# A change to a kernel

A Trainium2 kernel in raw Bass. Each change is traced through the code before it is run; then its result is given, and at the end why.

## The inputs

From the reference program:

~~~python
kernel_name = 'mk_recurrent_d2_jaxref_r8_f7e1cc'
~~~

The reference program's inputs, by name, type and shape:

~~~text
L0_attn_x: float32 [4, 256, 256]
L0_attn_Wq: float32 [256, 256]
L0_attn_Wk: float32 [256, 256]
L0_attn_Wv: float32 [256, 256]
L0_attn_Wo: float32 [256, 256]
L0_ffn_router_weight: float32 [16, 256]
L0_ffn_router_bias: float32 [16]
L0_ffn_gate_up_proj: float32 [16, 256, 512]
L0_ffn_gate_up_proj_bias: float32 [16, 512]
L0_ffn_down_proj: float32 [16, 256, 256]
L0_ffn_down_proj_bias: float32 [16, 256]
L1_attn_Wqk: float32 [256, 256]
L1_attn_bqk: float32 [256]
L1_attn_Wv: float32 [256, 256]
L1_attn_bv: float32 [256]
L1_attn_Wu: float32 [256, 256]
L1_attn_bu: float32 [256]
L1_attn_Wo: float32 [256, 256]
L1_attn_bo: float32 [256]
L1_attn_ln_g: float32 [256]
L1_attn_ln_b: float32 [256]
L1_ffn_router_w: float32 [256, 32]
L1_ffn_w_gate: float32 [32, 256, 96]
L1_ffn_w_up: float32 [32, 256, 96]
L1_ffn_w_down: float32 [32, 96, 256]
L1_ffn_ws_gate: float32 [256, 512]
L1_ffn_ws_up: float32 [256, 512]
L1_ffn_ws_down: float32 [512, 256]
~~~

## The kernel

This version passes the check below. Parts that the changes do not touch are left out, as marked.

~~~python
import concourse.bass as bass
from concourse import mybir
from contextlib import ExitStack
P = 128
D = 256
KD = D // P
TOK = 1024
NTT = TOK // P
TOPK = 4
HEADS, DH = 16, 16
BATCH, SEQ = 4, 256
HALF = 8
# ... lines 13 to 16 left out
LIMIT, ALPHA = 7.0, 1.702
EPS = 1e-5
PARTS = 2.0 ** 15
HALF_ROWS = P // 2
# ... lines 21 to 23 left out
NT0, NT1 = tiles_needed(E0, P), tiles_needed(E1, HALF_ROWS)
C_ID, C_IOTA, C_TOK, C_MASK, C_TRI, C_BD, C_PMOD, C_PART, C_HALF, C_END = (0, 128, 256, 264, 520, 648, 776, 777, 778, 779)
C_COS, C_SIN, C_ALL = C_END, C_END + 2 * SEQ, C_END + 4 * SEQ
def constants():
# ... lines 28 to 36 left out
    half = DH // 2
    freq = (np.float32(1.0) / np.float32(10000.0) ** (np.arange(half, dtype=np.float32) / np.float32(half))).astype(np.float32)
    ang = (np.arange(SEQ, dtype=np.float32)[None, :] * freq[np.arange(P) % half][:, None]).astype(np.float32)
    for w, scale in ((0, -np.float32(DH) ** -0.5), (1, np.float32(1.0))):
# ... lines 41 to 46 left out
def build_program(nc, x, consts, wqkv0, wo0, wr0, rb0, gub0, dnb0, gu0, dn0,
# ... lines 48 to 51 left out
    with ctx:
        def sb(name, shape, dt=f32):
            return ctx.enter_context(nc.sbuf_tensor(name, shape, dt))
        def sem(name):
            return ctx.enter_context(nc.semaphore(name))
# ... lines 57 to 62 stand in the diff
        tokid = cst[:, C_TOK:C_TOK + NTT]
        bdiag = cst[:, C_BD:C_BD + P]
# ... lines 65 to 67 left out
        maskz = cst[:, C_MASK:C_MASK + 2 * P]
# ... lines 69 to 72 left out
        ones_e = sb("ones_e", [P, E1])
        big = sb("experts", [P, E0 * KD * 2 * F0 + E0 * KD * D])
# ... lines 75 to 102 left out
        heads_qk = [big[:, at:at + 4096].rearrange("p (w q t) -> p w q t", w=2, q=4) for at in (4096, 8192)]
# ... lines 104 to 111 left out
        xg = til[:, 0:1024].rearrange("p (s n) -> p s n", s=4)
        xgT = til[:, 1024:1536].rearrange("p (s k t) -> p s k t", s=2, k=KD)
        gbuf = til[:, 1536:2048].rearrange("p (s n) -> p s n", s=2)
        ubuf = til[:, 2048:2560].rearrange("p (s n) -> p s n", s=2)
        sig = til[:, 2560:3072].rearrange("p (s n) -> p s n", s=2)
        hT = til[:, 3584:4096].rearrange("p (s k t) -> p s k t", s=2, k=KD)
# ... lines 118 to 121 left out
        hT1 = til[0:F1, 3584:4096].rearrange("p (s c t) -> p s c t", s=2, c=2)
        xn_free = xn[:, :, :].rearrange("p t n -> p (t n)")
# ... lines 124 to 129 stand in the diff
        shs = til[:, 2048:3072].rearrange("p (s t) -> p s t", s=2)
        a1T = til[:, 3072:3584].rearrange("p (s k t) -> p s k t", s=2, k=KD)
        fbuf = til[:, 3584:4096].rearrange("p (s n) -> p s n", s=2)
        fsig = til[:, 512:1536].rearrange("p (s n) -> p s n", s=4)
        rou = sb("rou", [P, 3584])
        ohs = [a.bitcast(bf16) for a in (big[:, 15360:15616], rou[:, 0:512])]
        sl4 = rou[:, 512:1536]
        amat = rou[:, 1536:3584].bitcast(fp16).rearrange("p (i h n j) -> p i h n j", i=NTT, h=2, j=2)
        bmat = til[:, 2048:3072].bitcast(fp16).rearrange("p (i h n j) -> p i h n j", i=NTT, h=2, j=2)
        eqt = til[:, 3072:4096].bitcast(fp16).rearrange("p (i h n j) -> p i h n j", i=NTT, h=2, j=2)
# ... lines 140 to 145 stand in the diff
        wt_parts = big[:, 15616:16128].bitcast(bf16).rearrange("p (t g u e) -> p t g u e", t=NTT, g=4, u=2)
        ident_bf = big[:, 16128:16192].bitcast(bf16)
        wt_turned = rou[:, 0:512].bitcast(bf16)
        wt_prod = rou[:, 512:1024].rearrange("p (t k e) -> p t k e", t=NTT, k=TOPK)
        wt_full, wt_rest = (rou[:, at:at + P].rearrange("p (t e) -> p t e", t=NTT) for at in (1024, 1152))
# ... lines 151 to 175 left out
        selc = sb("selc", [96, NT0], bf16)
        bcol = sb("bcol", [P, 4, NT0])
# ... lines 178 to 180 left out
        wtile = sb("wtile", [P, NT1])
        stk = sb("stk", [P, 2, 2, SEQ])
        ost = stk[:, 0, :, 0:P]
        wbs = [a.bitcast(fp16)
# ... lines 185 to 191 stand in the diff
        psf = ps[:, :, :].rearrange("p b n -> p (b n)")
        s_x = [sem(f"x_in{h}") for h in range(2)]
# ... lines 194 to 205 left out
        class Layer:
            def __init__(self, n):
# ... lines 208 to 213 left out
                self.xn_stored = sem(f"xn_stored{n}")
                self.xT_done = sem(f"xnT_done{n}")
# ... lines 216 to 222 left out
                self.wexp_out = sem(f"top_exps{n}")
# ... lines 224 to 228 left out
                self.lists = sem(f"lists_owners_weights{n}")
                self.xg_full = [sem(f"gathered{n}_{j}") for j in range(4)]
                self.xgT_done = sem(f"gathered_turned{n}")
                self.xgT_ready = sem(f"xgT_ready{n}")
# ... lines 233 to 247 left out
                self.h_ready = sem(f"hidden_ready{n}")
                self.y_done = sem(f"down_done{n}")
                self.y_ready = sem(f"weighted_ready{n}")
# ... lines 251 to 255 left out
        L = [Layer(0), Layer(1)]
# ... lines 257 to 284 left out
        def run_tiles(s, stages):
            def slot4(work):
                return lambda t, j: work(t, t % 4)
            run_steps(s.NT, 4, [(lag, every, slot4(work)) for lag, every, work in stages])
        def run_double_tiles(stages):
            run_steps(NT1 // 2, NT1 // 2, stages)
        def run_pairs(stages):
            run_steps(BATCH * HEADS // 2, BATCH * HEADS // 2, stages)
        def logits_bank(s, p):
            return (2, 3, 4, 4)[p] if s.n else (2, 3, 6, 7)[p]
        def pairs(s, i):
            return wbs[i][:, 0:12 * s.NT].rearrange("p (h n j) -> p h n j", h=2, j=2)
        def narrow_bank(s, i):
            return 5 + i % 2 if s.n else 4 + i % 2
        MIXED = (("up", 0), ("up", 1), ("keys", 0), ("up", 2), ("keys", 1), ("queries", 0), ("up", 3), ("keys", 2),
                 ("queries", 1), ("up", 4), ("keys", 3), ("queries", 2), ("up", 5), ("queries", 3))
        def place_head(eng, half, n):
            q, r, f = n // 8, n // 2 % 4, n % 2
# ... lines 303 to 308 stand in the diff
        @block.sync
        def _(sp):
# ... lines 311 to 328 left out
            def store_xn(s):
                for i in range(NTT):
                    sp.wait_ge(s.xn_ready, i + 1)
                    sp.dma_start(xn_dram[s.n][i * P:(i + 1) * P, :], xn[:, i, :]).then_inc(s.xn_stored, 16)
# ... lines 333 to 336 left out
            def tile_weight(t):
                if t == 0:
                    sp.wait_ge(L[0].lists, 2)
# ... lines 340 to 345 left out
            def store_tiles(s):
                rows = ys_dram[s.n].rearrange("(t p) d -> t p d", p=P)
                def store(t, j):
                    sp.wait_ge(s.y_ready, t + 1)
                    sp.dma_start(rows[t], ybuf[:, j, :]).then_inc(s.y_stored[j], 16)
                def place_heads(half, k):
                    if k == 0:
                        sp.wait_ge(s_rope, NTT // 2 * (half + 1))
# ... lines 354 to 373 left out
            sp.wait_ge(L[0].y_done, NT0)
# ... lines 375 to 403 left out
        def _(po):
# ... lines 405 to 433 left out
            def rotate(i):
                at = slice(i % 2 * P, (i % 2 + 1) * P)
# ... lines 436 to 468 left out
            po.tensor_scalar(iota_t[:, :, :], iota[:, 0:P // 2].unsqueeze(2).broadcast_to([P, P // 2, 2]), float(P), None, ALU.mult).then_inc(s_tab, 1)
# ... lines 470 to 485 left out
        def _(ac):
# ... lines 487 to 489 left out
            def turned(s, i):
                ac.wait_ge(s.xT_done, i + 1)
                ac.activation(s.xnT[:, :, i * P:(i + 1) * P],
                              ps[:, i % 2, 0:D].rearrange("p (k t) -> p k t", k=KD), ACT.Copy).then_inc(s.xnT_ready, 1)
            def narrow(s, i):
                ac.wait_ge(s.nar_done, i + 1)
                to = v_rows[:, i, :] if s.n == 0 else u1r[:, i, :]
                ac.activation(to, ps[:, narrow_bank(s, i), 0:D], ACT.Copy).then_inc(s.nar_read, 1)
            def wide(s, i):
                ac.wait_ge(s.wide_done, i + 1)
                if s.n == 0:
                    ac.activation(qkT[:, i // 4, i % 4 // 2, i % 2, :], ps[:, 4 + i % 4, :], ACT.Copy).then_inc(s.wide_read, 1)
# ... lines 502 to 504 left out
            def top_exp(s):
                ac.wait_ge(s.lg_read, NTT // 2 + 1)
                ac.activation(wraw[:, :, :], wraw[:, :, :], ACT.Exp).then_inc(s.wexp_out, 1)
            def turn_and_project(s):
                if s.n == 0:
                    for i in range(NTT):
# ... lines 511 to 514 left out
                        ac.dma_start(xn_dram[0][i * P:(i + 1) * P, :], xn[:, i, :]).then_inc(s.xn_stored, 16)
# ... lines 516 to 528 left out
                for upto in columns:
                    for i in upto:
                        ac.wait_ge(s.eq_ready, i + 1)
                        ac.activation(bmat[:, i, :, 0:s.NT, :], eqt[:, i, :, 0:s.NT, :], ACT.Copy, scale=tokid[:, i:i + 1]).then_inc(s.b_ready, 1)
                    if copied == s.n + 1 and s.n == 1:
                        top_exp(s)
                    wide(s, copied)
# ... lines 536 to 542 stand in the diff
                if i % 4 == 0:
                    ac.wait_ge(s_vst, (2, 8)[i // 4])
                ac.activation(vst[:, i, :, 0:DH], v_rows[:, i, :].rearrange("p (h d) -> p h d", d=DH), ACT.Copy).then_inc(s_vst, 1)
            def tiles(s):
                def turn(t, j):
                    ac.wait_ge(s.xgT_done, t + 1)
                    if t >= 2:
                        ac.wait_ge(s.gu_done, t - 1)
                    ac.activation(xgT[:, j % 2, :, :], ps[:, j % 2, 0:D].rearrange("p (k t) -> p k t", k=KD), ACT.Copy)\
                      .then_inc(s.xgT_ready, 1)
                def turn_two(p, j):
                    ac.wait_ge(s.xgT_done, 2 * p + 2)
                    if p >= 2:
                        ac.wait_ge(s.gu_done, 2 * p - 2)
                    ac.activation(xgT1[:, p % 2, :, :, :], ps[:, p % 2, :].rearrange("p (c k t) -> p c k t", c=2, k=KD), ACT.Copy)\
# ... lines 558 to 564 stand in the diff
                    if p >= 2:
                        ac.wait_ge(s.h_ready, p - 1)
                    ac.activation(sig1[:, p % 2, :, 0:F1], ps[:, 2 + p % 2, 0:4 * F1].rearrange("p (c n) -> p c n", c=2)[:, :, 0:F1], ACT.Silu)\
                      .then_inc(s.sig_ready, 1)
                def copy_down(p, j):
                    t = 2 * p + 1
                    if p == 0:
                        ac.wait_ge(s_w1, 256)
                        ac.wait_ge(s.lists, 2)
                        ac.wait_ge(s_wo, BATCH)
                    if p == 1:
                        ac.wait_ge(s.xT_done, NTT)
# ... lines 577 to 581 left out
                    ac.activation(dn_second[t % 4], dn1_sb[:, bass.ds(e * D, D)], ACT.Copy).then_inc(s.dn_copied_act, 1)
                def weigh_two(p, j):
                    for t in (2 * p, 2 * p + 1):
                        weigh(t, t % 4)
                def weigh(t, j):
                    ac.wait_ge(s.y_done, t + 1 if s.n == 0 else t // 2 * 2 + 2)
                    if t >= 4:
                        ac.wait_ge(s.y_stored[j], (t - j) * 4)
                    if t == 0:
                        ac.wait_ge(s.lists, 3)
                    y = ps[:, 6 + t % 2, 0:D] if s.n == 0 else ps[:, 6 + t // 2 % 2, t % 2 * D:(t % 2 + 1) * D]
                    ac.activation(ybuf[:, j, :], y, ACT.Copy, scale=wtile[:, t:t + 1])\
# ... lines 594 to 601 stand in the diff
                        if k == 0:
                            ac.wait_ge(s_rope, NTT // 2 * (half + 1))
                        if 3 * k + 2 < 32:
                            place_head(ac, half, 3 * k + 2)
                def bias_rows(t, j):
                    if t == 14:
                        ac.wait_ge(s.rank_done, 4 + NTT)
                        ac.activation(wt_turned, ps[:, 4, :].bitcast(bf16), ACT.Copy).then_inc(s.wexp_out, 1)
                    if t in (17, 19, 21, 23):
                        b = (t - 17) // 2
                        ac.wait_ge(s.rank_done, 5 + NTT + b)
                        ac.activation(fsum2[:, 2 * b:2 * b + 2, :], ps[:, 5 - b % 2, :].rearrange("p (t n) -> p t n", t=2), ACT.Copy)\
                          .then_inc(s.wexp_out, 1)
                def row_silu(i, j):
                    ac.wait_ge(s_z, i * 3 + 3)
                    vu = rows1[:, 1:3, i, :]
                    ac.activation(vu, vu, ACT.Silu).then_inc(s_e, 1)
                if s.n == 1:
                    ac.wait_ge(s.xn_stored, 16 * NTT)
                def last_wide(t, j):
# ... lines 622 to 641 stand in the diff
                    ac.wait_ge(s_pv, p // 2 - 1)
                ac.activation(prT[2 * p % 8 + 1], ps[:, 5, 0:3 * P], ACT.Copy).then_inc(s_pTa, 1)
            def attended(n, j):
# ... lines 645 to 647 left out
                ac.activation(otb[:, n % 2 * SEQ:(n % 2 + 1) * SEQ], ps[:, 6, n % 2 * SEQ:(n % 2 + 1) * SEQ], ACT.Copy).then_inc(s_otr, 1)
            def turned0(n, j):
                ac.wait_ge(s_oT, n + 1)
                ac.activation(oTs[:, n % 2, :], ps[:, 7, 0:SEQ], ACT.Copy).then_inc(s_oTr, 1)
            def gate_tanh(b, j):
                ac.wait_ge(s_sum, b + 1)
# ... lines 654 to 661 stand in the diff
            tiles(L[1])
            ac.wait_ge(s_z, 3 * NTT)
            for b in range(BATCH):
                ac.activation(qexp[:, 2 * b:2 * b + 2, :], q1r[:, 2 * b:2 * b + 2, :], ACT.Exp).then_inc(s_qe, 1)
            def shared(n):
# ... lines 667 to 669 left out
                ac.activation(shs[:, n % 2, :], ps[:, n % 2, :], ACT.Silu).then_inc(s_shsig, 1)
            for what, n in MIXED:
                if what == "up":
# ... lines 673 to 690 left out
            for i in range(NTT):
# ... lines 692 to 699 left out
                ac.activation(fsig[:, i % 4, :], f1r[:, i, :], ACT.Silu).then_inc(L[1].fsig_ready, 1)
        @block.tensor
        def _(pe):
            now = [pe.alloc_register(f"expert_now{j}") for j in range(4)]
            before = [pe.alloc_register(f"expert_before{j}") for j in range(4)]
            def turn(s, i):
# ... lines 706 to 710 left out
                mm.then_inc(s.xT_done, 1)
# ... lines 712 to 842 left out
            def tiles(s):
                pe.wait_ge(s.lists, 2)
# ... lines 845 to 848 left out
                def experts(g, j):
# ... lines 850 to 857 left out
                def turn_two(p, j):
                    if p >= 2:
                        pe.wait_ge(s.xgT_ready, p - 1)
# ... lines 861 to 866 left out
                def up_two(p, j):
                    if p >= 2:
                        pe.wait_ge(s.h_ready, p - 1)
                    pe.wait_ge(s.xgT_ready, p + 1)
                    w = 2 * F1
                    for c in range(2):
                        t = 2 * p + c
                        at = slice(c * w, (c + 1) * w)
# ... lines 875 to 882 left out
                def turn_h_two(p, j):
                    if p == 0:
                        pe.wait_ge(s.wide_read, NTT)
                    pe.wait_ge(s.h_ready, p + 1)
# ... lines 887 to 891 left out
                def down_two(p, j):
                    if p >= 2:
                        pe.wait_ge(s.y_ready, 2 * p - 2)
                    if p == 1:
                        pe.wait_ge(s.lists, 3)
                    pe.wait_ge(s.hT_ready, p + 1)
                    for c in range(2):
                        t = 2 * p + c
                        at = slice(c * D, (c + 1) * D)
                        pe.wait_ge((s.dn_copied, s.dn_copied_act)[c], p + 1)
                        e = expert(t)
                        pe.matmul(ps[0:HALF_ROWS, 6 + p % 2, at], hT1[:, p % 2, c, 0:HALF_ROWS], dn[0:F1, bass.ds(e * D, D)],
                                  start=True, stop=True)
                        mm = pe.matmul(ps[HALF_ROWS:P, 6 + p % 2, at], hT1[:, p % 2, c, HALF_ROWS:P], dn_second[t % 4],
                                       start=True, stop=True)
                        mm.then_inc(s.y_done, 1)
                def turn(t, j):
                    pe.wait_ge(s.xg_full[j], (t + (4 - j)) * 4)
                    if t >= 2:
                        pe.wait_ge(s.xgT_ready, t - 1)
                    for k in range(KD):
                        mm = pe.transpose(ps[:, j % 2, k * P:(k + 1) * P], xg[:, j, k * P:(k + 1) * P], ident)
                    mm.then_inc(s.xgT_done, 1)
                def up(t, j):
                    if t >= 2:
                        pe.wait_ge(s.u_ready, t - 1)
                    b0, w = 2 + j % 2, 2 * s.F
                    pe.wait_ge(s.xgT_ready, t + 1)
                    pe.wait_ge(s.w_full[j], (t + (4 - j)) * 4)
                    for m in range(4):
                        for k in range(KD):
                            mm = pe.matmul(ps[:, b0, m * P:(m + 1) * P], gw[:, j, k * w + m * P:k * w + (m + 1) * P],
                                           xgT[:, j % 2, k, :], start=(k == 0), stop=(k == KD - 1))
                    mm.then_inc(s.gu_done, 1)
                def down(t, j):
                    if t == 0:
                        pe.wait_ge(s.wide_read, NTT)
                    if t >= 2:
                        pe.wait_ge(s.y_ready, t - 1)
                    if t == 1:
                        pe.wait_ge(s.lists, 3)
                    if t == 0:
                        pe.wait_ge(s_dn0, 80)
                    pe.wait_ge(s.h_ready, t + 1)
                    e = pe.snap((now if j == 0 else before)[j], min_val=0, max_val=s.E - 1)
                    for k in range(s.KF):
                        mm = pe.matmul(ps[:, 6 + j % 2, 0:D], hT[0:s.FP, j % 2, k, :],
                                       dn[0:s.FP, bass.ds(e * (s.KF * D) + k * D, D)],
                                       start=(k == 0), stop=(k == s.KF - 1))
                    mm.then_inc(s.y_done, 1)
                def bias_rows(t, j):
                    if t == 14:
# ... lines 944 to 947 left out
                    if t in (17, 19, 21, 23):
# ... lines 949 to 951 left out
                        pe.wait_ge(s.wexp_out, 2 + max(b - 1, 0))
# ... lines 953 to 956 left out
                def weights(t, j):
                    for i in (((0, 1, 2), (3, 4), (5, 6, 7), ()), (range(NTT), (), (), ()))[s.n][t] if t < 4 else ():
                        place_weights(s, i)
                def begin(t, j):
                    if t == 0:
                        wide(s, NTT - 1)
                    if t == 1 and s.n == 0:
                        pe.wait_ge(s.wide_read, 6)
                        pe.wait_ge(s_bsp, 1)
                        for m in range(4):
                            mm = pe.matmul(ps[:, 5, m * NT0:(m + 1) * NT0], gub_bf[:, m * P:(m + 1) * P], selc[:, :], start=True, stop=True)
# ... lines 968 to 982 stand in the diff
                    pe.wait_ge(s_heads[1], 16 * 32)
# ... lines 984 to 993 stand in the diff
            def dense(n, bank):
# ... lines 995 to 1001 left out
            def turn_probs(p, j):
                for h in (2 * p, 2 * p + 1):
                    pe.wait_ge(s_exp, h + 1)
# ... lines 1005 to 1011 stand in the diff
                    pe.wait_ge(L[0].y_ready, NT0)
# ... lines 1013 to 1019 left out
                for tt in range(2):
                    for r in range(4):
                        o = ps[32 * r:32 * r + 32, 6, n % 2 * SEQ + tt * P:(n % 2 + 1) * SEQ]
# ... lines 1023 to 1036 left out
            def turn_rows(m, j):
# ... lines 1038 to 1041 left out
            def project0(tt):
                def work(b, j):
                    if tt == 0:
                        pe.wait_ge(s_oTr, b * 2 + 2)
                    for k in range(KD):
                        mm = pe.matmul(ps[:, 7, tt * D:(tt + 1) * D], oTs[:, k, tt * P:(tt + 1) * P], wo0_sb[:, k, :],
                                       start=(k == 0), stop=(k == KD - 1))
                    if tt == 1:
                        mm.then_inc(s_wo, 1)
                return work
            def rows_ahead(turns, routers):
                def work(n, j):
                    if 0 in turns:
                        pe.wait_ge(s_mx, 4 * BATCH * HEADS // 2)
                    for i in turns:
                        turn(L[1], i)
# ... lines 1058 to 1064 stand in the diff
            route(L[1])
            tiles(L[1])
# ... lines 1067 to 1084 left out
            def keys_values(b):
                if b == 0:
                    pe.wait_ge(L[1].y_ready, NT1)
# ... lines 1088 to 1139 left out
        def _(ve):
# ... lines 1141 to 1146 left out
            def variances(s, h):
                ve.wait_ge(s_x[h], 16)
                for i in range(4 * h, 4 * h + 4):
                    ins = ve.bn_stats(bnst[:, i, :], xr[:, i, :])
                link(ins)
                for i in range(4 * h, 4 * h + 4):
                    ins = ve.bn_aggr(mv[:, i, :], bnst[:, i, :])
# ... lines 1154 to 1161 left out
            def picks(s, p):
                E = s.E
# ... lines 1164 to 1174 left out
                for i in (2 * p, 2 * p + 1):
                    ins = ve.max(top[:, i, :], lg[:, i, :])
                link(ins)
                for i in (2 * p, 2 * p + 1):
                    ins = ve.max_index(topi[:, i, :], top[:, i, :], lg[:, i, :])
# ... lines 1180 to 1194 left out
            def route(s):
                E, NT = s.E, s.NT
# ... lines 1197 to 1219 left out
                for i in range(NTT):
                    ve.tensor_tensor(eqt[:, i, :, 0:NT, :], iota_t[:, 0:NT, :].unsqueeze(1).broadcast_to([P, 2, NT, 2]),
                                     tile16[:, i, :, :].unsqueeze(2).broadcast_to([P, 2, NT, 2]), ALU.is_equal).then_inc(s.eq_ready, 1)
# ... lines 1223 to 1227 left out
                ve.tensor_scalar(slotu[s.n][:, :], slotf[:, :], 63.5, None, ALU.add).then_inc(s_dve, 1)
# ... lines 1229 to 1231 left out
                ve.scalar_tensor_tensor(out=gidx[:, 0:NT], in0=ps[:, 2, 0:NT], scalar=-1.0, in1=wtile[:, 0:NT], op0=ALU.add, op1=ALU.add)\
                  .then_inc(s.lists, 1)
                ve.wait_ge(s.rank_done, 3)
                ins = ve.tensor_copy(texi[:, :], ps[:, 3, 384:384 + P])
                if s.n == 0:
                    ins = ve.tensor_scalar(selc[:, :], ps[0:96, 3, 384:384 + NT], pmod[0:96, :], None, ALU.is_equal)
                ins.then_inc(s.lists, 1)
                if s.n == 0:
                    bias_parts()
                ve.wait_ge(s.wexp_out, 1)
# ... lines 1242 to 1261 left out
            def bias_weights(t, j):
# ... lines 1263 to 1277 left out
            def weights(s):
                NT = s.NT
                def weight_columns(i):
                    for h in range(2):
                        ins = ve.tensor_tensor(pairs(s, i)[:, h, :, :].rearrange("p (a t) j -> p a t j", a=3),
                                               eqt[:, i, h, 0:NT, :].unsqueeze(1).broadcast_to([P, 3, NT, 2]),
                                               wq[:, i, h, :, :].unsqueeze(2).broadcast_to([P, 3, NT, 2]), ALU.mult)
                    ins.then_inc(s.ab_ready, 1)
                def work(t, j):
                    for i in ((range(6), (6, 7), ()), (range(NTT), (), ()))[s.n][t] if t < 3 else ():
                        weight_columns(i)
# ... lines 1289 to 1296 stand in the diff
                    if t == 0:
                        ve.wait_ge(s.bcol_done, 1)
                        picked = ps[:, 5, 0:4 * NT0].rearrange("p (m t) -> p m t", m=4)
                        ve.tensor_copy(bcol[:, 0:2, :], picked[:, 0:2, :])
                        link(ve.tensor_scalar(bcol[:, 2:4, :], picked[:, 2:4, :], 1.0, None, ALU.add))
                def gate(t, j):
                    ve.wait_ge(s.gu_done, t + 1)
                    gu = ps[:, 2 + j % 2, :].rearrange("p (m t) -> p m t", m=4)
                    g2, u2 = (a[:, j % 2, :].rearrange("p (m t) -> p m t", m=2) for a in (gbuf, ubuf))
                    ve.tensor_scalar(g2[:, 0, :], gu[:, 0, :], bcol[:, 0, t:t + 1], LIMIT, ALU.add, ALU.min)
                    ve.tensor_scalar(g2[:, 1, :], gu[:, 1, :], bcol[:, 1, t:t + 1], LIMIT, ALU.add, ALU.min).then_inc(s.g_ready, 1)
                    ve.tensor_scalar(u2[:, 0, :], gu[:, 2, :], bcol[:, 2, t:t + 1], LIMIT + 1.0, ALU.add, ALU.min)
                    ve.tensor_scalar(u2[:, 1, :], gu[:, 3, :], bcol[:, 3, t:t + 1], LIMIT + 1.0, ALU.add, ALU.min).then_inc(s.u_ready, 1)
                    ve.wait_ge(s.u_ready, t + 1)
                    ve.scalar_tensor_tensor(out=ubuf[:, j % 2, :], in0=ubuf[:, j % 2, :], scalar=1.0 - LIMIT, in1=gbuf[:, j % 2, :],
                                            op0=ALU.max, op1=ALU.mult).then_inc(s.h1_ready, 1)
                    ve.wait_ge(s.h1_ready, t + 1)
# ... lines 1314 to 1321 stand in the diff
                        ve.wait_ge(s.hT_done, p - 1)
                    ve.tensor_tensor(rows_h[:, p % 2, :, 0:F], sig1[:, p % 2, :, 0:F],
                                     ps[:, 2 + p % 2, 0:4 * F].rearrange("p (c n) -> p c n", c=2)[:, :, F:2 * F], ALU.mult).then_inc(s.h_ready, 1)
                def copy_gate_up(p, j):
                    if p == 0:
                        ve.wait_ge(s_w1, 256)
                        ve.wait_ge(s.lists, 2)
                        ve.wait_ge(s.xT_done, NTT)
                        ve.wait_ge(s.xn_stored, 16 * NTT)
                    if p % 2 == 0:
                        ve.load(second[p // 2 % 2], texi[0:1, HALF_ROWS + 2 * p:HALF_ROWS + 2 * p + 4])
                    for t in (2 * p, 2 * p + 1):
# ... lines 1334 to 1336 left out
                        ve.tensor_copy(gu_second[t % 4], gu1_sb[:, bass.ds(e * (KD * 2 * F), KD * 2 * F)]).then_inc(s.gu_copied, 1)
# ... lines 1338 to 1343 left out
                def turned_two(p, j):
# ... lines 1345 to 1347 left out
                    ve.tensor_copy(hT1[:, p % 2, :, :], ps[0:F, 4 + p % 2, 0:2 * P].rearrange("p (c t) -> p c t", c=2)).then_inc(s.hT_ready, 1)
                def row_bias(w):
                    def work(i, j):
                        if i == 0 and w == 0:
                            ve.wait_ge(s_small1, 48)
                            ve.wait_ge(s.wide_read, NTT)
                            ve.wait_ge(s.nar_read, NTT)
                        row = rows1[:, w, i, :]
                        ve.tensor_tensor(row, row, b768_sb[:, w * D:(w + 1) * D], ALU.add).then_inc(s_z, 1)
                    return work
                def row_shift(i, j):
# ... lines 1359 to 1361 left out
                    ve.tensor_tensor(shift1[i // 4][:, i % 4, :], u1r[:, i, :], lnb_sb[:, :], ALU.mult).then_inc(s_rows, 1)
                def row_gain(i, j):
# ... lines 1364 to 1370 stand in the diff
                                      (4, 3, row_shift), (5, 3, row_gain)])
            link(ve.memset(ones_e[:, :], 1.0))
# ... lines 1373 to 1378 left out
            ve.tensor_copy(tri_bf[:, :], cst[:, C_TRI:C_TRI + P]).then_inc(s_cbf, 1)
            route(L[0])
# ... lines 1381 to 1393 stand in the diff
                    ve.wait_ge(s_pv, p // 2 - 1)
                ve.tensor_copy(prT[2 * p % 8], ps[:, 4, 0:3 * P]).then_inc(s_pTr, 1)
            def scale_rows(n, j):
# ... lines 1397 to 1400 left out
                ve.tensor_tensor(ost.rearrange("p t (h d) -> p t h d", d=DH), o[:, :, :, 0:DH],
                                 rec[:, :, :].unsqueeze(3).broadcast_to([P, 2, HALF, DH]), ALU.mult).then_inc(s_on, 1)
            def row_sums(b, j):
                for c in range(4):
                    ve.wait_ge(s_four[c], 32 * (b + 1))
                rows = slice(2 * b, 2 * b + 2)
                ve.tensor_tensor(fsum[:, rows, :], fsum[:, rows, :], fsum2[:, rows, :], ALU.add).then_inc(s_sum, 1)
            def gate0(b, j):
                ve.wait_ge(s_fe, b + 1)
                ve.scalar_tensor_tensor(out=fsil, in0=ftanh, scalar=1.0, in1=fsum[:, 2 * b:2 * b + 2, :], op0=ALU.add, op1=ALU.mult).then_inc(s_sil, 1)
            def residual(b, j):
                ve.wait_ge(s_sil, b + 1)
                ve.wait_ge(s_wo, b + 1)
                ve.scalar_tensor_tensor(out=fsil, in0=fsil, scalar=0.5, in1=ps[:, 7, :].rearrange("p (t n) -> p t n", t=2),
                                        op0=ALU.mult, op1=ALU.mult).then_inc(s_s, 1)
            def add_residual(b, j):
                ve.wait_ge(s_s, b + 1)
                rows = xr[:, bass.ds(b * 2, 2), :]
                ve.tensor_tensor(rows, rows, fsil, ALU.add).then_inc(s_x1, 1)
            def row_stats(b, j):
                ve.wait_ge(s_x1, b + 1)
                for tt in range(2):
                    ve.bn_stats(bnst[:, bass.ds(b * 2 + tt, 1), :].rearrange("p o n -> p (o n)"),
                                xr[:, bass.ds(b * 2 + tt, 1), :].rearrange("p o n -> p (o n)")).then_inc(s_x1n, 1)
            def row_moments(n):
                t0, t1 = EARLY_ROWS[n]
                ve.wait_ge(s_x1n, t1)
                for i in range(t0, t1):
                    ins = ve.bn_aggr(mv[:, i, :], bnst[:, i, :])
                link(ins)
                ve.tensor_scalar(sd[:, t0:t1], mv[:, t0:t1, 1], EPS, None, ALU.add).then_inc(L[1].ve_ready, 1)
            def rows_ahead(n):
                t0, t1 = EARLY_ROWS[n]
                ve.wait_ge(L[1].sd_ready, n + 1)
                for i in range(t0, t1):
                    ve.tensor_scalar(xn[:, i, :], xr[:, i, :], mv[:, i, 0:1], rstd[:, i:i + 1], ALU.subtract, ALU.mult)\
# ... lines 1437 to 1443 stand in the diff
                       (34, ONCE, lambda n, j: rows_ahead(1)),
                       (36, ONCE, lambda n, j: choices(L[1], 0)), (36, ONCE, lambda n, j: gate0(BATCH - 1, j)),
                       (36, ONCE, lambda n, j: picks(L[1], 1))])
# ... lines 1447 to 1451 left out
            def elu(b):
                two = slice(2 * b, 2 * b + 2)
                ve.wait_ge(s_qe, b + 1)
                link(ve.tensor_scalar(qexp[:, two, :], qexp[:, two, :], 1.0, -1.0, ALU.min, ALU.add))
                ve.scalar_tensor_tensor(out=q1r[:, two, :], in0=q1r[:, two, :], scalar=0.0, in1=qexp[:, two, :],
                                        op0=ALU.max, op1=ALU.add).then_inc(s_row1, 1)
            def shared(n):
                ve.wait_ge(s_shsig, n + 1)
                ve.tensor_tensor(shg[:, n // 4, n % 4, :], shs[:, n % 2, :], ps[:, 2 + n % 2, :], ALU.mult).then_inc(s_shr, 1)
            def combine(i):
# ... lines 1462 to 1464 left out
                ve.tensor_tensor(f1r[:, i, :], four[:, 0, :], four[:, 1, :], ALU.add).then_inc(s_f1, 1)
            elu(0)
            elu(1)
            for what, n in MIXED:
# ... lines 1469 to 1474 left out
                elif what == "keys":
# ... lines 1476 to 1478 left out
                    ve.tensor_tensor(kvb[:, n % 2, :, :], ps[:, 6 + n % 2, 0:D].rearrange("p (g n) -> p g n", g=2),
                                     bdiag.unsqueeze(1).broadcast_to([P, 2, P]), ALU.mult).then_inc(s_kvr, 1)
                else:
                    ve.wait_ge(s_a1, n + 1)
                    for tt in range(2):
                        ins = ve.bn_stats(bnst[:, 2 * n + tt, :], a1r[:, 2 * n + tt, :])
                    if n == BATCH - 1:
                        link(ins)
            for i in range(NTT):
                ins = ve.bn_aggr(mv[:, i, :], bnst[:, i, :])
            link(ins)
            ve.tensor_scalar(sd[:, :], mv[:, :, 1], EPS, None, ALU.add).then_inc(L[1].ve_ready, 1)
# ... lines 1491 to 1494 left out
            def mark(ins):
                chain[0] += 1
                ins.then_inc(s_dve, 1)
# ... lines 1498 to 1502 left out
                done["scale", i] = mark(ve.tensor_tensor(a1r[:, i, :], a1r[:, i, :], u1r[:, i, :], ALU.mult))
            def affine_shift(i):
                ve.wait_ge(s_dve, done["scale", i])
                ve.tensor_tensor(a1r[:, i, :], a1r[:, i, :], shift1[i // 4][:, i % 4, :], ALU.add).then_inc(s_a1n, 1)
            def finish_bias(i):
                ve.wait_ge(s_wo1, i + 1)
                ve.tensor_tensor(fbuf[:, i % 2, :], ps[:, i % 2, 0:D], bo1_sb, ALU.add).then_inc(s_s1, 1)
# ... lines 1510 to 1535 left out
def kernel(**inputs):
# ... lines 1537 to 1540 left out
    def rows(w):
        return np.ascontiguousarray(w.reshape(-1, P, w.shape[-1]).transpose(1, 0, 2))
    def experts(w):
# ... lines 1544 to 1577 left out
~~~

## The check

Each version is built for the chip and then run in the instruction-level simulator with its race detector on. The run must end, and the outputs must be finite and agree with the reference within bounds. A version can fail by a data race, a semaphore race, a deadlock, NaN or inf, wrong values, a read of memory that it has not written, or a refusal by the build. The simulator fills memory that was never written with NaN and refuses most reads of bytes that still belong to an earlier tile.

## Change 1, to the kernel above

~~~diff
--- before.py
+++ after.py
@@ -57,6 +57,7 @@
         xn_dram = [nc.dram_tensor(f"xn_rows{n}", (TOK, D), f32, kind="Internal").ap() for n in (0, 1)]
         ys_dram = [nc.dram_tensor(f"sorted_rows{n}", (nt * P, D), f32, kind="Internal").ap()
                    for n, nt in ((0, NT0), (1, NT1))]
+        EARLY = 8
         cst = sb("cst", [P, C_END])
         ident = cst[:, C_ID:C_ID + P]
         iota = cst[:, C_IOTA:C_IOTA + P]
@@ -124,6 +125,7 @@
         gu_second = [xn_free[:, n * 384:(n + 1) * 384] for n in range(4)]
         dn_second = [wo0_sb[0:F1, n, :] for n in range(2)] + [xn_free[0:F1, 1536 + n * D:1536 + (n + 1) * D] for n in range(2)]
         pr = [til[:, 384 * n:384 * (n + 1)] for n in range(6)]
+        pr_early = [xn_free[:, 384 * n:384 * (n + 1)] for n in range(4)]
         prT = [til[:, 384 * n:384 * (n + 1)] for n in range(6, 9)] + [big[:, 14336 + 384 * n:14336 + 384 * (n + 1)] for n in range(5)]
         otb = til[:, 3584:4096]
         shg = big[:, 6144:10240].rearrange("p (h m t) -> p h m t", h=2, m=4)
@@ -140,6 +142,7 @@
         fsum = rou[:, 0:2048].rearrange("p (t n) -> p t n", t=NTT)
         fsum2 = big[:, 12288:14336].rearrange("p (t n) -> p t n", t=NTT)
         fours = [(rou, big)[n // 2][:, n % 2 * 1024:(n % 2 + 1) * 1024].rearrange("p (k n) -> p k n", k=TOPK) for n in range(4)]
+        pr_early = [rou[:, 2048 + 384 * n:2048 + 384 * (n + 1)] for n in range(4)] + pr_early
         ftanh, fsil, oTs = (rou[:, at:at + 512].rearrange("p (t n) -> p t n", t=2) for at in (2048, 2560, 3072))
         rtmp = rou[:, 3072:3584].rearrange("p (f w t) -> p f w t", f=2, w=2)
         bias_f = big[:, 4096:4864]
@@ -185,7 +188,7 @@
                for a in [rou[:, 384 * n:384 * (n + 1)] for n in range(4)] + [til[:, 4096:4480], til[:, 4480:4864]]
                + [stk[:, n, :, :].rearrange("p w t -> p (w t)")[:, 0:384] for n in range(2)]]
         shift1 = (rou[:, 2048:3072].rearrange("p (t n) -> p t n", t=4), stk.rearrange("p a w t -> p (a w) t"))
-        mxs = sb("mxs", [P, 6, 2])
+        mxs = sb("mxs", [P, EARLY + 6, 2])
         ahead = sb("tables_ahead", [P, 1])
         rec = sb("rec", [P, 2, HALF])
         ps = ctx.enter_context(nc.psum_tensor("ps", [P, 8, 512], f32))
@@ -303,6 +306,17 @@
             head = HALF * (4 * q + r)
             eng.dma_start(heads_qk[half][32 * r + HALF * f:32 * r + HALF * (f + 1), :, q, :],
                           qkT[head:head + HALF, half, f, :, :]).then_inc(s_heads[half], 16)
+        def probs_of(h):
+            return pr_early[h] if h < EARLY else pr[(h - EARLY) % len(pr)]
+        def min_of(h):
+            return mxs[:, h if h < EARLY else EARLY + (h - EARLY) % len(pr), :]
+        def scores_of(h, tt):
+            if h >= EARLY:
+                return ps[:, h % 4, (slice(0, P), slice(P, 3 * P))[tt]]
+            if tt == 0:
+                return ps[:, 4 + h % 4 // 2, h // 4 * 2 * P + h % 2 * P:h // 4 * 2 * P + (h % 2 + 1) * P]
+            return ps[:, (0, 1, 6, 7)[h % 4], D:2 * D]
+        EARLY_TILES = (36, 37, 38, 39, 41, 42, 43, 44)
         EARLY_ROWS = ((0, 4), (4, 6), (6, 8))
         ONCE = BATCH * HEADS // 2
         block = ctx.enter_context(nc.Block())
@@ -536,7 +550,7 @@
                     copied += 1
                 if s.n == 0:
                     top_exp(s)
-                ac.activation(ahead[:, :], ones_e[:, 0:1], (ACT.Sigmoid, ACT.Silu)[s.n])
+                ac.activation(ahead[:, :], ones_e[:, 0:1], (ACT.Tanh, ACT.Silu)[s.n])
                 for i in range(copied, NTT - 1):
                     wide(s, i)
             def value_columns(i):
@@ -558,7 +572,7 @@
                       .then_inc(s.xgT_ready, 1)
                 def gate(t, j):
                     ac.wait_ge(s.g_ready, t + 1)
-                    ac.activation(sig[:, j % 2, 0:s.F], gbuf[:, j % 2, :], ACT.Sigmoid, scale=ALPHA)\
+                    ac.activation(sig[:, j % 2, 0:s.F], gbuf[:, j % 2, :], ACT.Tanh, scale=ALPHA / 2)\
                       .then_inc(s.sig_ready, 1)
                 def gate_two(p, j):
                     ac.wait_ge(s.gu_done, 2 * p + 2)
@@ -594,8 +608,6 @@
                       .then_inc(s.y_ready, 1)
                     if s.n == 0 and (34 <= t < 38 or t >= NT0 - 4):
                         value_columns(t - 34 if t < 38 else t - (NT0 - 8))
-                    if s.n == 0 and t == NT0 - 3:
-                        ac.activation(ahead[:, :], ones_e[:, 0:1], ACT.Exp)
                 def place_heads(t, j):
                     if 15 <= t < 26 or 27 <= t < 38:
                         half, k = t // 27, t - (15, 27)[t // 27]
@@ -622,20 +634,22 @@
                     if t == 0:
                         wide(s, NTT - 1)
                 if s.n == 0:
-                    run_tiles(s, [(0, 1, turn), (0, 1, last_wide), (4, 1, weigh), (1, 1, gate), (1, 1, place_heads), (2, 1, bias_rows)])
+                    run_tiles(s, [(0, 1, turn), (0, 1, last_wide), (4, 1, weigh), (1, 1, gate), (1, 1, place_heads), (2, 1, bias_rows), (2, 1, early_probs)])
                 else:
                     run_double_tiles([(0, 1, turn_two), (0, 1, last_wide), (1, 1, copy_down), (1, 1, gate_two), (2, 1, weigh_two), (3, 3, row_silu)])
+            def head_probs(h):
+                ac.wait_ge(s_mx, h * 2 + 2)
+                for tt, cols in ((0, slice(0, P)), (1, slice(P, 3 * P))):
+                    ins = ac.activation(probs_of(h)[:, cols], probs_of(h)[:, cols], ACT.Exp,
+                                        bias=min_of(h)[:, tt:tt + 1], scale=-1.0)
+                ins.then_inc(s_exp, 1)
+            def early_probs(t, j):
+                if t in EARLY_TILES:
+                    head_probs(EARLY_TILES.index(t))
             turn_and_project(L[0])
             tiles(L[0])
-            def probs(half):
-                def work(p, j):
-                    h = 2 * p + half
-                    ac.wait_ge(s_mx, h * 2 + 2)
-                    for tt, cols in ((0, slice(0, P)), (1, slice(P, 3 * P))):
-                        ins = ac.activation(pr[h % len(pr)][:, cols], pr[h % len(pr)][:, cols], ACT.Exp,
-                                            bias=mxs[:, h % len(pr), tt:tt + 1], scale=-1.0)
-                    ins.then_inc(s_exp, 1)
-                return work
+            def probs(half, first=6):
+                return lambda p, j: head_probs(2 * p + half) if p >= first else None
             def probs_turned_act(p, j):
                 ac.wait_ge(s_pT, 2 * p + 2)
                 if p >= 4:
@@ -654,8 +668,10 @@
                 ac.activation(ftanh, fsum[:, 2 * b:2 * b + 2, :], ACT.Tanh, scale=0.5).then_inc(s_fe, 1)
             def turned_rows(*tiles):
                 return lambda n, j: [turned(L[1], i) for i in tiles]
-            run_pairs([(13, 8, lambda b, j: gate_tanh(b, j) if b < BATCH - 1 else None), (1, 1, probs(1)), (2, 1, probs_turned_act),
-                       (8, 4, turned0), (0, 1, probs(0)), (4, 2, attended),
+            run_pairs([(13, 8, lambda b, j: gate_tanh(b, j) if b < BATCH - 1 else None), (1, 1, probs(1)),
+                       (3, ONCE, lambda n, j: head_probs(9)), (4, ONCE, lambda n, j: head_probs(11)), (2, 1, probs_turned_act),
+                       (8, 4, turned0), (0, 1, probs(0)), (2, ONCE, lambda n, j: head_probs(8)), (3, ONCE, lambda n, j: head_probs(10)),
+                       (4, 2, attended),
                        (33, ONCE, turned_rows(0, 1)), (34, ONCE, turned_rows(2, 3)), (34, ONCE, lambda n, j: gate_tanh(BATCH - 1, j)),
                        (37, ONCE, turned_rows(4, 5))])
             turn_and_project(L[1])
@@ -968,15 +984,17 @@
                         mm.then_inc(s.bcol_done, 1)
                 if s.n == 0:
                     def first_heads(t, j):
-                        if t == NT0 - 1:
-                            scores(0, 0)
-                    run_tiles(s, [(1, 1, up), (0, 1, turn), (0, 4, experts), (0, 1, begin), (1, 1, weights), (1, 1, bias_rows), (3, 1, first_heads), (3, 1, down)])
+                        if t in EARLY_TILES[0::4]:
+                            scores(EARLY_TILES.index(t) // 4, 0)
+                    run_tiles(s, [(1, 1, up), (0, 1, turn), (0, 4, experts), (0, 1, begin), (1, 1, weights), (1, 1, bias_rows), (0, 1, first_heads), (3, 1, down)])
                 else:
                     run_double_tiles([(0, 1, turn_two), (0, 1, begin), (2, 1, turn_h_two), (0, 2, experts_of_four), (1, 1, up_two), (1, 1, weights),
                                       (2, 1, down_two)])
             def scores(n, j):
                 if n == 0:
                     pe.wait_ge(s_heads[0], 16 * 32)
+                    pe.wait_ge(L[0].wexp_out, 2 + BATCH)
+                if n == EARLY // 4:
                     pe.wait_ge(L[0].xgT_ready, NT0)
                     pe.wait_ge(L[0].u_ready, NT0)
                 if n == 8:
@@ -984,10 +1002,10 @@
                 if n >= 1:
                     pe.wait_ge(s_mx, 8 * n)
                 at = n // 4 % 2 * SEQ
-                for tt, cols in ((0, slice(0, P)), (1, slice(P, 3 * P))):
+                for tt in range(2):
                     for r in range(4):
                         rows = slice(32 * r, 32 * r + DH)
-                        mm = pe.matmul(ps[:, r, cols], heads_qk[n // 8][rows, 0, n % 4, at + tt * P:at + (tt + 1) * P],
+                        mm = pe.matmul(scores_of(4 * n + r, tt), heads_qk[n // 8][rows, 0, n % 4, at + tt * P:at + (tt + 1) * P],
                                        heads_qk[n // 8][rows, 1, n % 4, at:at + (tt + 1) * P], start=True, stop=True)
                         if tt == 1:
                             mm.then_inc(s_sc, 1)
@@ -1005,7 +1023,7 @@
                     if p >= 1:
                         pe.wait_ge((s_pTr, s_pTa)[h % 2], p)
                     for n in range(3):
-                        mm = pe.transpose(ps[:, 4 + h % 2, n * P:(n + 1) * P], pr[h % len(pr)][:, n * P:(n + 1) * P], ident)
+                        mm = pe.transpose(ps[:, 4 + h % 2, n * P:(n + 1) * P], probs_of(h)[:, n * P:(n + 1) * P], ident)
                     mm.then_inc(s_pT, 1)
             def attend(n, j):
                 if n == 0:
@@ -1058,7 +1076,7 @@
                     for i in routers:
                         router(L[1], i)
                 return work
-            run_pairs([(0, 2, lambda n, j: scores(n, j) if n >= 1 else None), (2, 1, turn_probs), (8, 4, turn_rows),
+            run_pairs([(2, ONCE, lambda n, j: scores(2, j)), (0, 2, lambda n, j: scores(n, j) if n >= 3 else None), (2, 1, turn_probs), (8, 4, turn_rows),
                        (13, 8, project0(0)), (13, 8, project0(1)), (7, 4, turn_back), (4, 2, attend),
                        (33, ONCE, rows_ahead((0, 1), ())), (34, ONCE, rows_ahead((2, 3), ())), (35, ONCE, rows_ahead((), (0, 1))),
                        (36, ONCE, rows_ahead((), (2, 3))), (37, ONCE, rows_ahead((4, 5), (4, 5)))])
@@ -1289,8 +1307,25 @@
                     if t == (3, 2)[s.n]:
                         ve.wait_ge(s.rank_done, 3 + NTT)
                         link(ve.tensor_reduce(wtile[:, 0:NT], ps[:, 7, D:D + 3 * NT].rearrange("p (a t) -> p t a", a=3), AX.X, ALU.add))
-                        ve.tensor_scalar(wtile[:, 0:NT], wtile[:, 0:NT], 1.0 / PARTS, None, ALU.mult).then_inc(s.lists, 1)
+                        ve.tensor_scalar(wtile[:, 0:NT], wtile[:, 0:NT], (0.5, 1.0)[s.n] / PARTS, None, ALU.mult).then_inc(s.lists, 1)
                 return work
+            def head_smallest(h):
+                ve.wait_ge(s_sc, h + 1)
+                if h >= EARLY + len(pr):
+                    ve.wait_ge(s_pT, h - len(pr) + 1)
+                for tt, cols in ((0, slice(0, P)), (1, slice(P, 3 * P))):
+                    ve.tensor_tensor_reduce(out=probs_of(h)[:, cols], in0=scores_of(h, tt), in1=maskz[:, (1 - tt) * P:2 * P],
+                                            scale=1.0, scalar=3.0e38, op0=ALU.add, op1=ALU.min,
+                                            accum_out=min_of(h)[:, tt:tt + 1]).then_inc(s_mx, 1)
+            def early_smallest(t, j):
+                if t in EARLY_TILES:
+                    h = EARLY_TILES.index(t)
+                    if h == 0:
+                        ve.wait_ge(s_rope, NTT)
+                    if h == 4:
+                        ve.wait_ge(L[0].xn_stored, 16 * NTT)
+                        ve.wait_ge(L[0].xT_done, NTT)
+                    head_smallest(h)
             def tiles(s):
                 F = s.F
                 def bias_columns(t, j):
@@ -1314,8 +1349,8 @@
                     ve.wait_ge(s.sig_ready, t + 1)
                     if t >= 2:
                         ve.wait_ge(s.y_done, t - 1)
-                    ve.tensor_tensor(hT[:, j % 2, :, :], ubuf[:, j % 2, :].rearrange("p (m t) -> p m t", m=2),
-                                     sig[:, j % 2, :].rearrange("p (m t) -> p m t", m=2), ALU.mult).then_inc(s.h_ready, 1)
+                    ve.scalar_tensor_tensor(out=hT[:, j % 2, :, :], in0=sig[:, j % 2, :].rearrange("p (m t) -> p m t", m=2), scalar=1.0,
+                                            in1=ubuf[:, j % 2, :].rearrange("p (m t) -> p m t", m=2), op0=ALU.add, op1=ALU.mult).then_inc(s.h_ready, 1)
                 def gate_two(p, j):
                     ve.wait_ge(s.sig_ready, p + 1)
                     if p >= 2:
@@ -1364,7 +1399,7 @@
                     ve.wait_ge(s_rows, 2 * i + 1)
                     ve.tensor_tensor(u1r[:, i, :], u1r[:, i, :], lng_sb, ALU.mult).then_inc(s_rows, 1)
                 if s.n == 0:
-                    run_tiles(s, [(1, 1, bias_columns), (1, 1, gate), (0, 1, weights(s)), (0, 1, bias_weights)])
+                    run_tiles(s, [(1, 1, bias_columns), (1, 1, early_smallest), (1, 1, gate), (0, 1, weights(s)), (0, 1, bias_weights)])
                 else:
                     run_double_tiles([(2, 1, turned_two), (0, 1, copy_gate_up), (0, 1, weights(s)), (1, 1, gate_two), (1, 1, copy_down),
                                       (1, 3, row_bias(0)), (1, 3, row_bias(1)), (2, 3, row_bias(2)),
@@ -1381,13 +1416,7 @@
             tiles(L[0])
             def smallest(p, j):
                 for h in (2 * p, 2 * p + 1):
-                    ve.wait_ge(s_sc, h + 1)
-                    if h >= len(pr):
-                        ve.wait_ge(s_pT, h - len(pr) + 1)
-                    for tt, cols in ((0, slice(0, P)), (1, slice(P, 3 * P))):
-                        ve.tensor_tensor_reduce(out=pr[h % len(pr)][:, cols], in0=ps[:, h % 4, cols], in1=maskz[:, (1 - tt) * P:2 * P],
-                                                scale=1.0, scalar=3.0e38, op0=ALU.add, op1=ALU.min,
-                                                accum_out=mxs[:, h % len(pr), tt:tt + 1]).then_inc(s_mx, 1)
+                    head_smallest(h)
             def probs_turned(p, j):
                 ve.wait_ge(s_pT, 2 * p + 1)
                 if p >= 4:
@@ -1437,7 +1466,8 @@
                       .then_inc(L[1].xn_ready, 1)
             def first(work):
                 return lambda b, j: work(b, j) if b < BATCH - 1 else None
-            run_pairs([(0, 1, smallest), (2, 1, probs_turned), (13, 8, first(gate0)), (17, 8, row_stats), (13, 8, residual), (15, 8, add_residual),
+            run_pairs([(2, ONCE, lambda n, j: smallest(4, j)), (3, ONCE, lambda n, j: smallest(5, j)),
+                       (0, 1, lambda p, j: smallest(p, j) if p >= 6 else None), (2, 1, probs_turned), (13, 8, first(gate0)), (17, 8, row_stats), (13, 8, residual), (15, 8, add_residual),
                        (7, 4, scale_rows), (12, 8, first(row_sums)),
                        (30, ONCE, lambda n, j: row_moments(0)), (32, ONCE, lambda n, j: rows_ahead(0)),
                        (33, ONCE, lambda n, j: row_moments(1)), (33, ONCE, lambda n, j: row_sums(BATCH - 1, j)),
~~~

### Trace

1. Inventory of the hunks.
- `EARLY = 8`; `pr_early` ends as four blocks in `rou[:, 2048:3584]` (heads 0-3) plus four in `xn_free[:, 0:1536]` (heads 4-7).
- `mxs` grows from 6 to 14 pairs, 64 bytes per partition.
- `scores_of`: early heads use banks 4/5 for `tt` 0, and columns 256:512 of banks 0, 1, 6, 7 for `tt` 1.
- ScalarE: Sigmoid becomes Tanh at `ALPHA / 2`; `early_probs` at lag 2; the Exp preload is removed; heads 8-11 move to pair steps 2-4.
- TensorE: `scores(0)` and `scores(1)` run at tile steps 36 and 41; the `xgT_ready`/`u_ready` waits move to n = 2.
- VectorE: `head_smallest`, `early_smallest` at lag 1, `(sig + 1) * ubuf`, weights times 0.5.

2. Values. Is the sigmoid rewrite right? sigmoid(a·g) equals 0.5·(1 + tanh(a·g/2)). `scale=ALPHA / 2`, `scalar=1.0 ... op0=ALU.add, op1=ALU.mult` and `(0.5, 1.0)[s.n] / PARTS` supply exactly those parts. Layer 1 keeps 1.0 and its own Silu. The down matmul is linear, and the factor is applied in `weigh`. The bias path leaves through `fsum2`, not `wtile`.

3. SBUF for heads 0-3. Four blocks end at 2048 + 1536 = 3584, the size of `rou`. Rope's `rtmp` at 3072:3584 overlaps heads 2 and 3, but `ve.wait_ge(s_rope, NTT)` stands before head 0. `amat` belongs to routing; `place_weights` still reads it in the first tile steps, and VectorE waits for `rank_done` `3 + NTT` long before the early heads. Later, `oTs` and `ftanh` reuse the bytes only after the early heads have been turned and attended. No overlap is left live.

4. SBUF for heads 4-7. `xn` tiles 0-5 must have been stored and turned. `ve.wait_ge(L[0].xn_stored, 16 * NTT)` and `ve.wait_ge(L[0].xT_done, NTT)` close both. VectorE refills `xn` only from pair step 32, long after `probs_turned` has waited for these heads' `s_pT`.

5. Counts. `scores(0)` gives `s_sc` 4; VectorE steps 37-40 raise `s_mx` to 8; `scores(1)` at step 41 waits for 8. Heads 4-7 make it 16, which `scores(2)` needs. Heads 8-11 make it 24 for `scores(3)` at pair step 6. ScalarE issues 8 at step 2, 9 then 10 at step 3, 11 at step 4, 12 at step 6, then 13 and 14 at step 7, so `s_exp` stays in head order. Head 14 waits for `s_pT` 9, which is head 8 turned at TensorE step 6. The last heads keep the old lag.

6. Can the tile loop lock? At step 41 TensorE waits for VectorE step 40. VectorE's preceding gate needs `up(38)` and `down(36)`, both issued by TensorE step 39. ScalarE's head 0 at step 38 needs VectorE step 37, which needs TensorE step 36. No cycle appears in these lines. `L[0].wexp_out` reaches 1 + 1 + 4 = 6 at the fourth bias copy, tile 23, so `2 + BATCH` is met.

7. Banks 4 and 5. The `wexp_out` wait orders the scores after the last `fsum2` copy. `scores(2)` waits `s_mx` 16 before `turn_probs(0)` follows it on TensorE, so the early minima have left these banks. Within one call, however, r = 0 and r = 1 read operands at `rows = slice(32 * r, 32 * r + DH)`, which are different row tiles, and both write bank 4; r = 2 and r = 3 share bank 5. The old code gave each r its own bank, `ps[:, r, cols]`. The Trainium skill's PSUM page says different row tiles may not write one bank at once and that software must separate them. Nothing separates these consecutive matmuls.

8. Banks 0 and 1, step 36. The TensorE order is `up(35)`, `turn(36)`, `scores(0)`, `down(33)`. `turn(36)` has j = 0 and writes `ps[:, 0, 0:256]`, then raises `xgT_done` to 37. ScalarE's `turn(36)` then reads `ps[:, 0, 0:D]` on that count. The `tt` 1 matmul for head 0 writes `ps[:, 0, 256:512]` on all partitions with `start=True`. Does a wait put it after the ScalarE read? The waits in `scores(0)` are `s_heads[0]` and `wexp_out`; both can be satisfied already. `L[0].xgT_ready` is now tested only under `if n == EARLY // 4:`. `turn(36)` itself waits for `xgT_ready` 35, which concerns tile 34. Thus TensorE write and ScalarE read of bank 0, every quadrant, are unordered.

9. Do disjoint columns excuse that? By the Trainium skill's PSUM page, two engines collide per bank and quadrant even at disjoint columns. The kernel's own lines guard that case: layer 1's `weigh` waits `t // 2 * 2 + 2`, both halves of the bank, and `down(1)` waits `lists` 3 before writing bank 7 columns 0:256 while the weight sums sit at 256 upward.

10. The other direction. VectorE at step 37 reads bank 0 columns 256:512 for head 0. `turn(38)` waits only for `xgT_ready` 37 and writes bank 0; no `s_mx` wait stands in `turn`. `down` likewise waits on `y_ready`, not `s_mx`, so head 2's read of bank 6 can meet a down write. `scores(1)` at step 41 repeats step 8 with `turn(41)` in bank 1.

11. Remaining places. `head_smallest` has one PSUM tensor input and an SBUF mask, legal on VectorE. Every new probability byte is written by VectorE before Exp reads it, under `s_mx` 2h + 2. `scores(2)` regains the `xgT_ready` and `u_ready` waits before banks 0-3 are written, and the part of `til` that `pr` uses is free of tile work by then.

12. Weighing. Numbers, counts and SBUF reuse hold. What stays open is PSUM: half-used banks shared by engines with no wait between them, met first at tile step 36, and the row tiles sharing banks 4 and 5. By bytes alone these accesses are disjoint, so a pass remains possible if only bytes are compared. By the bank rule, a data race is the forecast.

Verdict before the run: it fails with a data race (chance of passing: 40 in 100).

### Result

The version failed with a data race.

~~~text
PsumBankConflict: PSUM bank conflict (core 0): PE WRITE(ps) and the earlier PE WRITE(ps) both use PSUM bank 4, partitions 0-31, and nothing orders them: the earlier instruction is PE instruction #611 and engine PE is only synchronized with PE instructions through #598. PSUM collision: two Tensor Engine matmuls from different row tiles (stationary operands at SBUF partitions 0 and 32, tiling mode 32x128) write the same PSUM bank quadrant (partitions 0-127 and 0-127) without ordering. The PE array runs different row tiles of one tiling mode concurrently; on trn2 this is NRT error 1004 (PSUM_COLLISION) at 4 or more fp32 columns per matmul and silently wrong sums at 1-2 columns.
Prior Instruction I-4601 :  PE Matmult wait:S[top_exps0]>=6 out=[dt.float32@ps_set+2048:[[4096, 128], [1, 128]]] in=[dt.float32@experts_set+6144:[[24576, 16], [1, 128]], dt.float32@experts_set+4096:[[24576, 16], [1, 128]]] start_tensor_calc=True stop_tensor_calc=True tile_size=(32, 128) tile_position=(0, 0) 
Current Instruction I-4602 :  PE Matmult out=[dt.float32@ps_set+2176:[[4096, 128], [1, 128]]] in=[dt.float32@experts_set+792576:[[24576, 16], [1, 128]], dt.float32@experts_set+790528:[[24576, 16], [1, 128]]] start_tensor_calc=True stop_tensor_calc=True tile_size=(32, 128) tile_position=(32, 0) 
~~~

## Trying a fix

Trace step 7 found this: bank 4 in the message is the target of `scores(0)` for `tt` 0. I-4601 is r = 0, byte 2048, stationary at SBUF partition 0. I-4602 is r = 1, byte 2176, partition 32. A repair can give each row tile of a call its own bank and leave no half-used neighbours.

~~~diff
--- before.py
+++ after.py
@@ -312,9 +312,5 @@
             return mxs[:, h if h < EARLY else EARLY + (h - EARLY) % len(pr), :]
         def scores_of(h, tt):
-            if h >= EARLY:
-                return ps[:, h % 4, (slice(0, P), slice(P, 3 * P))[tt]]
-            if tt == 0:
-                return ps[:, 4 + h % 4 // 2, h // 4 * 2 * P + h % 2 * P:h // 4 * 2 * P + (h % 2 + 1) * P]
-            return ps[:, (0, 1, 6, 7)[h % 4], D:2 * D]
+            return ps[:, 4 + h % 2 if h < EARLY else h % 4, (slice(0, P), slice(P, 3 * P))[tt]]
         EARLY_TILES = (36, 37, 38, 39, 41, 42, 43, 44)
         EARLY_ROWS = ((0, 4), (4, 6), (6, 8))
@@ -985,11 +981,12 @@
                 if s.n == 0:
                     def first_heads(t, j):
-                        if t in EARLY_TILES[0::4]:
-                            scores(EARLY_TILES.index(t) // 4, 0)
+                        if t in EARLY_TILES[0::2]:
+                            h = EARLY_TILES.index(t)
+                            scores(h // 4, 0, h % 4, 2)
                     run_tiles(s, [(1, 1, up), (0, 1, turn), (0, 4, experts), (0, 1, begin), (1, 1, weights), (1, 1, bias_rows), (0, 1, first_heads), (3, 1, down)])
                 else:
                     run_double_tiles([(0, 1, turn_two), (0, 1, begin), (2, 1, turn_h_two), (0, 2, experts_of_four), (1, 1, up_two), (1, 1, weights),
                                       (2, 1, down_two)])
-            def scores(n, j):
+            def scores(n, j, first=0, count=4):
                 if n == 0:
                     pe.wait_ge(s_heads[0], 16 * 32)
@@ -1000,9 +997,9 @@
                 if n == 8:
                     pe.wait_ge(s_heads[1], 16 * 32)
-                if n >= 1:
-                    pe.wait_ge(s_mx, 8 * n)
+                if n >= 1 or first > 0:
+                    pe.wait_ge(s_mx, 8 * n + 2 * first)
                 at = n // 4 % 2 * SEQ
                 for tt in range(2):
-                    for r in range(4):
+                    for r in range(first, first + count):
                         rows = slice(32 * r, 32 * r + DH)
                         mm = pe.matmul(scores_of(4 * n + r, tt), heads_qk[n // 8][rows, 0, n % 4, at + tt * P:at + (tt + 1) * P],
~~~

Early heads now go two at a time, even ones whole in bank 4 and odd ones in bank 5. Each pair waits until VectorE has read the previous one, and banks 0, 1, 6 and 7 lose their early scores, which closes steps 8 to 10 too. Issue at tiles 36, 38, 41 and 43 needs `s_mx` 0, 4, 8 and 12. The 4 comes from VectorE step 38 before its gate, so no cycle shows. Left-out waits or an SBUF race remain the risk. Chance of passing: 80 in 100.

The patched version passed the check.

The run confirms a cure for the reported pair, in the simulator and not on a chip. Nothing tested alone that leaving banks 0, 1, 6 and 7 closes steps 8 to 10. "byte 2048" and "byte 2176" are false: with 4096 per partition and 512 per bank, both count fp32 elements. Given up is the overlap of four row tiles: heads 2 and 3 now wait until VectorE has read heads 0 and 1.

## Why change 1 failed

The deciding rule is in the Trainium skill's PSUM page: different row tiles of one tiling mode may not write one bank and quadrant at once, and issue order on TensorE does not separate them. Before the change, `ps[:, r, cols]` gave each row tile its own bank, and `s_mx` stood between two calls. A chip would be harmed: the page measures error 1004 for such writes at 4 or more fp32 columns, and these have 128.

The trace in hindsight. Step 7 decided it, naming `ps[:, r, cols]` as the former protection. Step 12 named the shared half-used banks before the row tiles; the pair reported is step 7's, and within `scores(0)` the `tt` 0 matmuls are issued before any `tt` 1 matmul. Step 10 says that `turn(38)` waits only for `xgT_ready` 37; `turn` also waits for `xg_full[j]`, which counts gathers and not VectorE's reads of the scores. The faults of steps 8 and 10 were not run to a message; the patched version does not have them, since its early scores use banks 4 and 5 alone. The result settles that disjoint columns do not excuse two row tiles.

To carry over. When matmuls from different row tiles are moved to new PSUM places, list the bank of each row tile in issue order; any two from different row tiles of one tiling mode in one bank and quadrant race where no wait or explicit drain orders them, even with disjoint columns.
